# A change to a kernel

A Trainium2 kernel in raw Bass. Each change is traced through the code before it is run; then its result is given, and at the end why.

## The inputs

From the reference program:

~~~python
kernel_name = 'mk_macaron_d1_jaxref_r8_b98d78'
_drawn_inputs = setup_inputs
def setup_inputs(seed: int=0):
    np.random.seed(seed)
    _w = jnp.asarray
    def _L0_attn_setup():
        import jax, jax.numpy as jnp
        import numpy as np
        B, N, D = (2, 256, 128)
        H = 16
        HD = D // H
        NEG = -1e+30
        key = jax.random.key(seed)
        ks = jax.random.split(key, 6)
        s = 0.02
        return {'x': jax.random.normal(ks[0], (B, N, D), dtype=jnp.float32), 'Wq': jax.random.normal(ks[1], (D, D), dtype=jnp.float32) * s, 'Wk': jax.random.normal(ks[2], (D, D), dtype=jnp.float32) * s, 'Wv': jax.random.normal(ks[3], (D, D), dtype=jnp.float32) * s, 'Wo': jax.random.normal(ks[4], (D, D), dtype=jnp.float32) * s, 'Wf': jax.random.normal(ks[5], (D, H), dtype=jnp.float32) * s}
    _L0_attn_in = _L0_attn_setup()
    def _L0_ffn_setup():
        import jax, jax.numpy as jnp
        import numpy as np
        TOP_K = 2
        key = jax.random.key(seed)
        k1, k2, k3 = jax.random.split(key, 3)
        B, S, H, E = (4, 256, 128, 8)
        hidden_states = jax.random.normal(k1, (B, S, H), dtype=jnp.float32)
        Wg = jax.random.normal(k2, (H, E), dtype=jnp.float32) * H ** (-0.5)
        We = jax.random.normal(k3, (E, H, H), dtype=jnp.float32) * H ** (-0.5)
        be = jnp.zeros((E, H), dtype=jnp.float32)
        return {'hidden_states': hidden_states, 'Wg': Wg, 'We': We, 'be': be}
    _L0_ffn_in = _L0_ffn_setup()
    _d = {'L0_attn_x': _L0_attn_in['x'], 'L0_attn_Wq': _L0_attn_in['Wq'], 'L0_attn_Wk': _L0_attn_in['Wk'], 'L0_attn_Wv': _L0_attn_in['Wv'], 'L0_attn_Wo': _L0_attn_in['Wo'], 'L0_attn_Wf': _L0_attn_in['Wf'], 'L0_ffn_Wg': _L0_ffn_in['Wg'], 'L0_ffn_We': _L0_ffn_in['We'], 'L0_ffn_be': _L0_ffn_in['be']}
    _x0 = _d['L0_attn_x']
    _d['L0_attn_x'] = jax.random.normal(jax.random.fold_in(jax.random.key(seed), 1), (16, 256, 128), dtype=_x0.dtype)
    del _x0
    return _d
def setup_inputs(seed=0):
    import zlib
    import numpy as np
    out = dict(_drawn_inputs(seed))
    spreads = {'L0_ffn_be': (0.0, 0.1)}
    factors = {'L0_attn_Wq': 8.0, 'L0_attn_Wk': 8.0, 'L0_attn_Wf': 7.049}
    for name, (base, spread) in spreads.items():
        noise = np.random.default_rng([zlib.crc32(name.encode()), seed]).standard_normal(out[name].shape)
        drawn = base * np.exp(spread * noise) if base else spread * noise
        out[name] = jnp.asarray(drawn.astype(out[name].dtype))
    for name, factor in factors.items():
        out[name] = (out[name] * factor).astype(out[name].dtype)
    return out
~~~

## The kernel

This version passes the check below. Parts that the changes do not touch are left out, as marked.

~~~python
import concourse.bass as bass
from concourse import mybir
from contextlib import ExitStack
FP32 = mybir.dt.float32
FP32R = mybir.dt.float32r
BF16 = mybir.dt.bfloat16
U32 = mybir.dt.uint32
ALU = mybir.AluOpType
ACT = mybir.ActivationFunctionType
AX = mybir.AxisListType
P = 128
EPS = 1e-5
BANK = 512
def at_least(eng, sem, value):
    if isinstance(value, int) and value <= 0:
        return
    eng.wait_ge(sem, value)
def wait_apart(eng, sem, value, counted):
    eng.wait_ge(sem, value)
    eng.sem_inc(counted, 1)
def run_steps(eng, step, first, last, body, unroll, after=None):
    lo, hi = body
    for i in range(first, lo):
        step(i, i)
        if after is not None:
            after(i)
    with eng.Fori(0, (hi - lo) // unroll) as k:
        for part in range(unroll):
            step(k * unroll + (lo + part), lo + part)
    for i in range(hi, last):
        step(i, i)
def run_layers(eng, moe1, attention, moe2, groups, seqs, after=None):
    def moe_steps(part, first, last, after=None):
        run_steps(eng, lambda i, s: [part(i, s, k) for k in range(4)], first, last, (2, groups - 2), 2, after)
    def beside(order, i_attention, moe, i_moe):
        for at, which in enumerate(order):
            done = order[:at].count(which)
            if which == "a":
                attention(i_attention, i_attention, done)
            else:
                moe(i_moe, i_moe, done)
    moe_steps(moe1, -2, groups - 2, after)
# ... lines 43 to 49 left out
def constants(nc, ctx, w, c):
    sem = lambda name: ctx.enter_context(nc.semaphore(name))
# ... lines 52 to 54 left out
    E, D = c["E"], P
    def load_weights(sp):
        sp.dma_start(c["we"][:, :, :], w["We"].rearrange("e h d -> h e d")).then_inc(experts_in, 16)
        sp.dma_start(c["wg"][:, :], w["Wg"]).then_inc(experts_in, 16)
    def load_rest(sp):
        sp.wait_ge(zeroed, 1)
        for part in range(3):
            for q in range(4):
                row = 32 * part + q * E
                sp.dma_start(c["bias"][row:row + E, q * D:(q + 1) * D], w["be"]).then_inc(bias_in, 16)
        for name in ("Wq", "Wk", "Wv", "Wf"):
            sp.dma_start(c[name][:, :], w[name]).then_inc(small_in, 16)
        for half in range(2):
            sp.dma_start(c["Wo"][half * 64:(half + 1) * 64, :],
                         w["Wo"].rearrange("(g v r) d -> v g r d", g=4, v=2)[half]).then_inc(small_in, 16)
    def make(pool):
        nc.gpsimd.memset(c["minus_half"][:, :], -0.5).then_inc(pool_made, 1)
        nc.gpsimd.memset(c["ident"][:, :], 0.0).then_inc(filled, 1)
        nc.gpsimd.memset(c["bias"][:, :], 0.0).then_inc(zeroed, 1)
        pool.wait_ge(filled, 1)
        nc.gpsimd.affine_select(out=c["ident"][:, :], in_=c["ident"][:, :], compare_op=ALU.not_equal, fill=1.0,
                                base=0, pattern=[[-1, P]], channel_multiplier=1).then_inc(filled, 1)
        nc.gpsimd.iota(c["expert_no"][:, :], pattern=[[1, E]], base=0, channel_multiplier=0,
                       allow_small_or_imprecise_dtypes=True).then_inc(pool_made, 1)
        pool.wait_ge(pool_made, 2)
    def split_high(act):
        nc.scalar.preload_act_table_set("natural_log_exp_and_others")
        act.wait_ge(experts_in, 16 * 2)
        nc.scalar.activation(c["we_hi"][:, :], c["we"][:, :, :].rearrange("p e d -> p (e d)"), ACT.Copy).then_inc(split_hi, 1)
        nc.scalar.activation(c["wg_hi"][:, :], c["wg"][:, :], ACT.Copy).then_inc(split_hi, 1)
    def split_low(dve):
        dve.wait_ge(split_hi, 2)
        nc.vector.tensor_tensor(c["wg_lo"][:, :], c["wg"][:, :], c["wg_hi"][:, :].bitcast(FP32), ALU.subtract)
        nc.vector.tensor_tensor(c["we_lo"][:, :], c["we"][:, :, :].rearrange("p e d -> p (e d)"),
                                c["we_hi"][:, :].bitcast(FP32), ALU.subtract).then_inc(weights_split, 1)
        dve.wait_ge(pool_made, 2)
    def split_bias(dve):
        dve.wait_ge(bias_in, 16 * 12)
        nc.vector.tensor_copy(c["bias_split"][:, :], c["bias"][:, :]).then_inc(bias_hi, 1)
        dve.wait_ge(bias_hi, 1)
        nc.vector.tensor_tensor(c["bias_split"][64:96, :], c["bias"][64:96, :],
                                c["bias_split"][64:96, :].bitcast(FP32), ALU.subtract).then_inc(bias_hi, 1)
# ... lines 97 to 99 left out
def moe_tiles(nc, ctx, E, Q, D):
    sb = lambda name, shape, dt: ctx.enter_context(nc.sbuf_tensor("m_" + name, shape, dt))
# ... lines 102 to 127 left out
def moe_layer(nc, ctx, c, made, tiles, banks, x_all, tag, x_dram=None, out_dram=None, before=None):
    E, Q, G = c["E"], 4, x_all.shape[1] // 4
    D = P
    sem = lambda name: ctx.enter_context(nc.semaphore(tag + name))
# ... lines 132 to 152 left out
    CH = 8
    def load_group(sp, g):
        at_least(sp, x_in, g * 16)
        sp.dma_start(x_all[:, bass.ds(g * Q, Q), :],
                     x_dram[bass.ds(g * (Q * P), Q * P), :].rearrange("(q p) d -> p q d", p=P)).then_inc(x_in, 16)
    def store(sp):
        with sp.Fori(0, G) as g:
            sp.wait_ge(upper_used, g * Q + Q)
            sp.dma_start(out_dram[bass.ds(g * (Q * P), Q * P), :].rearrange("(q p) d -> p q d", p=P),
                         x_all[:, bass.ds(g * Q, Q), :]).then_inc(stored, 16)
        sp.wait_ge(stored, 16 * G)
    def gpsimd(pool):
        def add_upper(i, q):
            t = i * Q + q
            pool.wait_ge(high_used, t + 1)
            nc.gpsimd.tensor_tensor(pair[:, q % 2], scaled[:, q % 2, 0:2], scaled[:, q % 2, 2:4],
                                    ALU.add).then_inc(pair_done, 1)
            pool.wait_ge(pair_done, t + 1)
            at_least(pool, upper_used, t - 1)
            nc.gpsimd.tensor_tensor(upper[:, q % 2], pair[:, q % 2, 0], pair[:, q % 2, 1],
                                    ALU.add).then_inc(upper_done, 1)
        def rstd_of(n, b):
            wait_apart(pool, mom_done, n, pool_waited)
            nc.gpsimd.tensor_scalar(var_eps[:, b], moments[:, b, :, 1], EPS, None, ALU.add).then_inc(eps_done, 1)
            nc.gpsimd.tensor_scalar(neg_mean[:, b], moments[:, b, :, 0], -1.0, None, ALU.mult).then_inc(neg_done, 1)
            pool.wait_ge(eps_done, n)
            nc.gpsimd.tensor_tensor(rstd[:, b], var_eps[:, b], c["minus_half"][:, 0:Q],
                                    ALU.pow).then_inc(rstd_done, 1)
            pool.wait_ge(neg_done, n)
            pool.wait_ge(rstd_done, n)
            nc.gpsimd.tensor_tensor(shift[:, b], neg_mean[:, b], rstd[:, b], ALU.mult).then_inc(shift_done, 1)
        def part(i, s, q):
            N, B, b, n = s + 2 < G, 0 <= s, s % 2, i + 3
            if B:
                add_upper(i, q)
            if q == 0 and N and not (x_dram is not None and s == -1):
                rstd_of(n, b)
            if q == 0 and x_dram is not None and s == -2:
                rstd_of(2, 1)
        return part
    def scalar(act):
        def experts(i, s, q):
            t = i * Q + q
            act.wait_ge(y_ready, t + 1)
            at_least(act, pair_done, t - 1)
            for j in range(4):
                last = nc.scalar.activation(scaled[:, q % 2, j], y_high[q % 2][:, j * D:(j + 1) * D], ACT.Copy,
                                            scale=gates[:, s % 2, q, 4 + j:5 + j])
            last.then_inc(high_used, 1)
        def exp_gap(i):
            act.wait_ge(chain, (i + 1) * CH + 2)
            nc.scalar.activation(egap[:, :], gap[:, :], ACT.Exp).then_inc(egap_ready, 1)
        def part(i, s, q):
            b, n = s % 2, i + 3
            N, A, B = s + 2 < G, -1 <= s and s + 1 < G, 0 <= s
# ... lines 208 to 226 left out
    def vector(dve):
# ... lines 228 to 230 left out
        def expert(i, s, q, j):
            t = i * Q + q
            if j == 0:
                dve.wait_ge(y_ready, t + 1)
            else:
                dve.wait_ge(low_chain, t * 4 + j)
            nc.vector.scalar_tensor_tensor(out=lower[:, q % 2, j], in0=y_low[q % 2][:, j * D:(j + 1) * D],
                                           scalar=gates[:, s % 2, q, j:j + 1],
                                           in1=tile(t) if j == 0 else lower[:, q % 2, j - 1],
                                           op0=ALU.mult, op1=ALU.add).then_inc(low_chain, 1)
        def finish(t, q):
            dve.wait_ge(upper_done, t + 1)
            dve.wait_ge(low_chain, t * 4 + 4)
            nc.vector.tensor_tensor(tile(t), lower[:, q % 2, 3], upper[:, q % 2], ALU.add).then_inc(upper_used, 1)
        def after_link(n, k):
            dve.wait_ge(chain, (n - 1) * CH + k)
        def first_groups():
            for g in range(2):
                dve.wait_ge(x_in, (g + 1) * 16)
                for k in range(Q):
                    last = nc.vector.bn_stats(stats[:, k], tile(g * Q + k))
                last.then_inc(stat_done, 1)
                dve.wait_ge(stat_done, g + 1)
                for k in range(Q):
                    last = nc.vector.bn_aggr(moments[:, g, k], stats[:, k])
                last.then_inc(mom_done, 1)
                dve.wait_ge(mom_done, g + 1)
        def part(i, s, q):
            N, A, B = s + 2 < G, -1 <= s and s + 1 < G, 0 <= s
# ... lines 260 to 267 left out
            if q == 0 and N and not early:
                if x_dram is not None:
                    dve.wait_ge(x_in, m * 16)
                else:
                    dve.wait_ge(before["x_done"], 2 * m)
                for k in range(Q):
# ... lines 274 to 293 left out
            if q == 2 and A:
# ... lines 295 to 297 left out
                dve.wait_ge(egap_ready, n)
                nc.vector.tensor_scalar(denom[:, :], egap[:, :], 2.0, 2.0, ALU.mult, ALU.add).then_inc(chain, 1)
            if q == 3 and A:
                after_link(n, 6)
# ... lines 302 to 326 left out
            if q == 2 and A:
                after_link(n, 4)
                nc.vector.tensor_tensor(g12[:, 1], egap[:, :], g12[:, 0], ALU.mult).then_inc(chain, 1)
            if B:
                expert(i, s, q, 3)
            if q == 2 and A:
                after_link(n, 5)
                nc.vector.tensor_tensor(hot[:, :, :, :], hot[:, :, :, :],
                                        g12[:, :, :].unsqueeze(3).broadcast_to([P, 2, Q, E]), ALU.mult).then_inc(chain, 1)
            if q == 3 and s == G - 1:
                finish(G * Q - 1, 1)
        return part
    def tensor(pe):
        def experts(i, s, q):
            t = i * Q + q
            b = s % 2
            at_least(pe, low_chain, (t - 1) * 4)
            at_least(pe, high_used, t - 1)
            hi, lo = xt_hi[:, b, q * P:(q + 1) * P], xt_lo[:, b, q * P:(q + 1) * P]
            H = 4 * D
            for k, (x_part, w_part) in enumerate(((hi, c["we_hi"]), (hi, c["we_lo"]), (lo, c["we_hi"]))):
                nc.tensor.matmul(y_low[q % 2][:, :], x_part, w_part[:, 0:H], start=k == 0, stop=k == 2)
                last = nc.tensor.matmul(y_high[q % 2][:, :], x_part, w_part[:, H:2 * H], start=k == 0, stop=k == 2)
            last.then_inc(y_ready, 1)
        def part(i, s, q):
            a, n = (s + 1) % 2, i + 2
            N, A, B = s + 2 < G, -1 <= s and s + 1 < G, 0 <= s
# ... lines 354 to 381 left out
            if q == 3 and N:
                pe.wait_ge(xn_done, i + 3)
                if B:
                    pe.wait_ge(bias_added, i + 1)
                else:
                    at_least(pe, lo_ready, n)
                for k in range(Q):
# ... lines 389 to 393 left out
def attention_layer(nc, ctx, c, made, banks, x_all, S_LEN, before):
    H, D = c["H"], P
    NSEQ = x_all.shape[1] // 2
    HD = D // H
    NG, NU = 4, H // 4
    HW = 16
    ROWS = 3 * HD + 2
    KR = NG * ROWS
    KM = KR + 2
    KD = KM + 3
    SCALE = float(HD) ** -0.5
    N = S_LEN
    sb = lambda name, shape, dt: ctx.enter_context(nc.sbuf_tensor("a_" + name, shape, dt))
    sem = lambda name: ctx.enter_context(nc.semaphore("a_" + name))
    stats = sb("stats", [P, 2, 6], FP32)
    moments = sb("moments", [P, 2, 2], FP32)
    var_eps = sb("var_eps", [P, 2], FP32)
    rstd = sb("rstd", [P, 2], FP32)
    xn = sb("xn", [P, 2, D], FP32)
    xt = sb("xt", [P, N], FP32)
    f = sb("f", [H, N], FP32)
    neg_abs = sb("neg_abs", [H, N], FP32)
    exp_f = sb("exp_f", [H, N], FP32)
    log_f = sb("log_f", [H, N], FP32)
    log_sig = sb("log_sig", [H, N], FP32)
    neg_c = sb("neg_c", [H, N], FP32)
    c_parts = sb("c_parts", [H, 2, N], FP32R)
    wq_dgu = sb("wq_dgu", [P, D], FP32)
    wk_dgu = sb("wk_dgu", [P, D], FP32)
    ones_row = sb("ones_row", [H, N], FP32)
    zero_row = sb("zero_row", [P, N], FP32)
    ones_r = sb("ones_r", [2, NU * N], FP32R)
    q_parts = sb("q_parts", [P, 2, N], FP32R)
    k_parts = sb("k_parts", [P, 2, N], FP32R)
    q_rows = [sb(f"q_rows{b}", [KD, H, N], FP32R) for b in range(3)]
    k_rows = [sb(f"k_rows{b}", [KD, NU, N], FP32R) for b in range(3)]
    q_dense = sb("q_dense", [KR, NU, P], FP32R)
    k_heads = sb("k_heads", [KR, H, P], FP32R)
    v_sb = [sb(f"v{b}", [P, 2 * H // 2, 3, HW], FP32) for b in range(3)]
    neg_max = sb("neg_max", [P, 2, H], FP32)
    max_parts = sb("max_parts", [P, 2, 2, H], FP32R)
    max_t = [sb(f"max_t{t}", [2 * H, P], FP32R) for t in range(2)]
    weights = [sb(f"weights{n}", [P, 8, P], FP32) for n in range(6)]
    out_t = sb("out_t", [P, 2, 2 * P], FP32)
    recip = sb("recip", [P, 2, H], FP32)
    attn = sb("attn", [P, 2, H, HD], FP32)
    attn_t = sb("attn_t", [P, N], FP32)
    ident16 = sb("ident16", [P, P], BF16)
    mask16 = sb("mask16", [P, 4, P], BF16)
    later_q = sb("later_q", [3, 2, P], FP32)
    later_k = sb("later_k", [3, 2, P], FP32)
    score_bank = banks[0:2]
    wt_bank = banks[2:4]
    out_bank = banks[4:6]
    side_bank = banks[6]
    proj_bank = banks[7]
    q_ps, k_ps = proj_bank[:, 0:N], proj_bank[:, N:2 * N]
    set_up, zeroed, ones_in, v_zeroed = sem("set_up"), sem("zeroed"), sem("ones_in"), sem("v_zeroed")
    stat_done, mom_done, eps_done = sem("stat_done"), sem("mom_done"), sem("eps_done")
    rstd_done, xn_done = sem("rstd_done"), sem("xn_done")
    xt_ready, xt_copied = sem("xt_ready"), sem("xt_copied")
    f_ready, f_copied, neg_abs_done = sem("f_ready"), sem("f_copied"), sem("neg_abs_done")
    exp_done, log_done, log_sig_done = sem("exp_done"), sem("log_done"), sem("log_sig_done")
    c_done, c_hi_done, c_lo_done = sem("c_done"), sem("c_hi_done"), sem("c_lo_done")
    qk_ready, qk_hi_done, qk_lo_done = sem("qk_ready"), sem("qk_hi_done"), sem("qk_lo_done")
    v_ready, v_copied = sem("v_ready"), sem("v_copied")
    rows_in, direct_in, dense_set = sem("rows_in"), sem("direct_in"), sem("dense_set")
    scores_ready, max_done = sem("scores_ready"), sem("max_done")
    max_hi_done, max_split = sem("max_hi_done"), sem("max_split")
    max_t_ready, max_copied = sem("max_t_ready"), sem("max_copied")
    max_in = [sem("max_in0"), sem("max_in1")]
    wt_ready, wt_exp, wt_causal, av_done = sem("wt_ready"), sem("wt_exp"), sem("wt_causal"), sem("av_done")
    later_set, zero_set = sem("later_set"), sem("zero_set")
    out_copied, turned_ready = sem("out_copied"), sem("turned_ready")
    recip_done, attn_done = sem("recip_done"), sem("attn_done")
    attn_t_ready, attn_t_copied = sem("attn_t_ready"), sem("attn_t_copied")
    proj_ready, proj_added = sem("proj_ready"), sem("proj_added")
    dve_waited, sp_waited, pool_waited = sem("dve_waited"), sem("sp_waited"), sem("pool_waited")
    k_stored, q_stored, c_stored, w_ordered = sem("k_stored"), sem("q_stored"), sem("c_stored"), sem("w_ordered")
    LOADS = NG + 1
    raw = lambda tile: tile[(slice(None),) * len(tile.shape)].bitcast(FP32)
    q_dram = nc.dram_tensor("q_stage", (3, 3 * HD, NG, NU, N), FP32, kind="Internal").ap()
    k_dram = nc.dram_tensor("k_stage", (3, ROWS, NG, NU, N), FP32, kind="Internal").ap()
    f_part = lambda s: 2 if s >= 0 else 3
    def constant_rows(sp):
        sp.wait_ge(zeroed, 4)
        ones = ones_r[:, :].bitcast(FP32).rearrange("r (u n) -> r u n", u=NU)
        for b in range(3):
            for g in range(NG):
                sp.dma_start(raw(q_rows[b])[NG * 3 * HD + g:KR:NG, NU * g:NU * (g + 1), :], ones).then_inc(ones_in, 16)
            sp.dma_start(raw(k_rows[b])[KR:KM, :, :], ones).then_inc(ones_in, 16)
        sp.wait_ge(dense_set, 2)
        sp.wait_ge(later_set, 5)
        for b in range(3):
            sp.dma_start(raw(q_rows[b])[KM:KD, :, :], later_q[:, :, :].rearrange("a t n -> a (t n)").unsqueeze(1)
                         .broadcast_to([3, H, N])).then_inc(ones_in, 16)
            sp.dma_start(raw(k_rows[b])[KM:KD, :, :], later_k[:, :, :].rearrange("a t n -> a (t n)").unsqueeze(1)
                         .broadcast_to([3, NU, N])).then_inc(ones_in, 16)
    def sync(sp):
        def step(i, s):
            if 0 <= s + 1 < NSEQ:
                b, n = (s + 1) % 3, i + 2
                if 0 <= s:
                    wait_apart(sp, scores_ready, i * 12 + 1, sp_waited)
                at_least(sp, wt_ready, (i - 1) * 12)
                sp.wait_ge(q_stored, n * 16 * 3)
                def load_direct():
                    sp.dma_start(raw(q_dense)[0:NG * 3 * HD, :, :],
                                 q_dram[b, :, :, :, 0:P].rearrange("r g u n -> (r g) u n")).then_inc(direct_in, 16)
                    sp.wait_ge(k_stored, n * 16 * 3)
                    sp.wait_ge(c_stored, n * 16 * 2)
                    for g in range(NG):
                        sp.dma_start(raw(k_heads)[g:KR:NG, NU * g:NU * (g + 1), :],
                                     k_dram[b, :, g, :, 0:P]).then_inc(direct_in, 16)
                if s < 0:
                    load_direct()
                for g in range(NG):
                    sp.dma_start(raw(q_rows[b])[g:NG * 3 * HD:NG, NU * g:NU * (g + 1), :],
                                 q_dram[b, :, g]).then_inc(rows_in, 16)
                wait_apart(sp, k_stored, n * 16 * 3, sp_waited)
                sp.wait_ge(c_stored, n * 16 * 2)
                sp.dma_start(raw(k_rows[b])[0:KR, :, :], k_dram[b].rearrange("r g u n -> (r g) u n")).then_inc(rows_in, 16)
                if 0 <= s:
                    sp.wait_ge(scores_ready, i * 12 + 4)
                    load_direct()
            if 0 <= s + 2 < NSEQ:
                b, n = (s + 2) % 3, i + 3
                sp.wait_ge(qk_lo_done, n * 2)
                for r, part in enumerate((0, 1, 0)):
                    sp.dma_start(k_dram[b, r * HD:(r + 1) * HD].rearrange("d g u n -> (d g u) n"),
                                 raw(k_parts)[:, part, :]).then_inc(k_stored, 16)
                for r, part in enumerate((0, 0, 1)):
                    sp.dma_start(q_dram[b, r * HD:(r + 1) * HD].rearrange("d g u n -> (d g u) n"),
                                 raw(q_parts)[:, part, :]).then_inc(q_stored, 16)
                sp.wait_ge(c_lo_done, n)
                for part in range(2):
                    sp.dma_start(k_dram[b, 3 * HD + part].rearrange("g u n -> (g u) n"), raw(c_parts)[:, part, :]).then_inc(c_stored, 16)
        run_steps(sp, step, -2, NSEQ + 2, (2, 2 + (NSEQ - 4) // 3 * 3), 3)
    def set_up_rows(pool, b):
        nc.gpsimd.memset(q_rows[b][:, :, :].bitcast(U32), 0).then_inc(zeroed, 1)
    def zero_rows(act, b):
        act.wait_ge(zero_set, 1)
        nc.scalar.activation(q_rows[b][:, :, :], zero_row[0:KD, :].unsqueeze(1).broadcast_to([KD, H, N]),
                             ACT.Copy).then_inc(zeroed, 1)
    def set_up_zero(pool):
        nc.gpsimd.memset(zero_row[:, :], 0.0).then_inc(zero_set, 1)
    def set_up_dense(pool):
        nc.gpsimd.memset(raw(q_dense), 1.0).then_inc(dense_set, 1)
        nc.gpsimd.memset(k_heads[:, :, :].bitcast(U32), 0).then_inc(dense_set, 1)
    def set_up_columns(pool):
        for b in range(3):
            nc.gpsimd.memset(v_sb[b][:, :, :, :], 0.0).then_inc(v_zeroed, 1)
            pool.wait_ge(v_zeroed, b + 1)
            nc.gpsimd.memset(v_sb[b][:, :, 0:3:2, HD:HD + 1], 1.0)
    def set_up_masks(pool):
        nc.gpsimd.memset(ones_r[:, :].bitcast(FP32), 1.0).then_inc(zeroed, 1)
        nc.gpsimd.memset(ones_row[:, :], 1.0)
        nc.gpsimd.memset(ident16[:, :], 0.0)
        nc.gpsimd.memset(later_q[:, :, :], 0.0).then_inc(later_set, 1)
        nc.gpsimd.memset(later_k[:, :, :], 1.0).then_inc(later_set, 1)
        nc.gpsimd.memset(mask16[:, :, :], 0.0).then_inc(set_up, 1)
        pool.wait_ge(set_up, 1)
        nc.gpsimd.affine_select(out=ident16[:, :], in_=ident16[:, :], compare_op=ALU.not_equal, fill=1.0,
                                base=0, pattern=[[-1, P]], channel_multiplier=1)
        pool.wait_ge(later_set, 2)
        nc.gpsimd.affine_select(out=later_q[:, :, :], in_=later_q[:, :, :], compare_op=ALU.is_ge, fill=-1e30,
                                base=-32, pattern=[[0, 2], [1, P]], channel_multiplier=-32).then_inc(later_set, 1)
        nc.gpsimd.affine_select(out=later_k[:, :, :], in_=later_k[:, :, :], compare_op=ALU.is_ge, fill=0.0,
                                base=-32, pattern=[[0, 2], [1, P]], channel_multiplier=-32).then_inc(later_set, 1)
        pool.wait_ge(later_set, 4)
        nc.gpsimd.affine_select(out=later_k[:, :, :], in_=later_k[:, :, :], compare_op=ALU.is_ge, fill=0.0,
                                base=63, pattern=[[0, 2], [-1, P]], channel_multiplier=32).then_inc(later_set, 1)
        nc.gpsimd.affine_select(out=mask16[:, :, :], in_=mask16[:, :, :], compare_op=ALU.is_ge, fill=-1e30,
                                base=0, pattern=[[0, 4], [-1, P]], channel_multiplier=1).then_inc(set_up, 1)
        pool.wait_ge(set_up, 2)
    def gpsimd(pool):
        def causal(i, s, k):
            wait_apart(pool, wt_exp, i * 12 + 2 * k + 2, pool_waited)
            heads = slice(0, 8) if k < 2 else slice(4, 8)
            diagonal = weights[k][:, heads, :]
            nc.gpsimd.affine_select(out=diagonal, in_=diagonal, compare_op=ALU.is_ge, fill=0.0, base=0,
                                    pattern=[[0, heads.stop - heads.start], [1, P]],
                                    channel_multiplier=-1).then_inc(wt_causal, 1)
        def rstd_of(n):
            pool.wait_ge(eps_done, n)
            nc.gpsimd.tensor_tensor(rstd[:, :], var_eps[:, :], c["minus_half"][:, 0:2], ALU.pow).then_inc(rstd_done, 1)
        def split_max(i, s, t):
            wait_apart(pool, max_done, i * 12 + (12 if t else 4), pool_waited)
            nc.gpsimd.tensor_tensor(max_parts[:, t, 0], neg_max[:, t], zero_row[:, 0:H], ALU.add).then_inc(max_hi_done, 1)
            pool.wait_ge(max_hi_done, i * 2 + t + 1)
            nc.gpsimd.tensor_tensor(max_parts[:, t, 1], neg_max[:, t], max_parts[:, t, 0].bitcast(FP32),
                                    ALU.subtract).then_inc(max_split, 1)
        def part(i, s, j):
            if j == 2 and 0 <= s < NSEQ:
                split_max(i, s, 0)
            if j == 5 and 0 <= s < NSEQ:
                split_max(i, s, 1)
            if 0 <= s - 1 < NSEQ:
                causal(i - 1, s - 1, j)
            if s == -2 and j == 0:
                rstd_of(i + 3)
            if j == 3 and 0 <= s + 3 < NSEQ:
                rstd_of(i + 4)
            if j == 5 and 0 <= s + 2 < NSEQ:
                n = i + 3
                pool.wait_ge(c_done, n)
                at_least(pool, c_stored, (n - 1) * 16 * 2)
                nc.gpsimd.tensor_tensor(c_parts[:, 0], neg_c[:, :], zero_row[0:H, :], ALU.add).then_inc(c_hi_done, 1)
                pool.wait_ge(c_hi_done, n)
                nc.gpsimd.tensor_tensor(c_parts[:, 1], neg_c[:, :], c_parts[:, 0].bitcast(FP32), ALU.subtract).then_inc(c_lo_done, 1)
        return part
    def order_columns(act):
        act.wait_ge(made["small_in"], 16 * 6)
        for ordered, name in ((wq_dgu, "Wq"), (wk_dgu, "Wk")):
            nc.scalar.activation(ordered[:, :].rearrange("p (d g u) -> p d g u", g=NG, u=NU),
                                 c[name][:, :].rearrange("p (g u d) -> p d g u", g=NG, u=NU), ACT.Copy).then_inc(w_ordered, 1)
    def scalar(act):
        def copy_max(i, s, t):
            act.wait_ge(max_t_ready, i * 2 + t + 1)
            at_least(act, max_in[t], i * 16 * 2)
            nc.scalar.activation(max_t[t][:, :], side_bank[0:2 * H, 0:P], ACT.Copy).then_inc(max_copied, 1)
        def send_max(i, s, t):
            act.wait_ge(max_copied, i * 2 + t + 1)
            for k in range(2):
                act.dma_start(raw(q_rows[s % 3])[KR + k:KR + k + 1, :, t * P:(t + 1) * P],
                              raw(max_t[t])[k * H:(k + 1) * H, :]).then_inc(max_in[t], 16)
        def exp(i, s, n):
            act.wait_ge(wt_ready, i * 12 + n + 1)
            if n % 2 == 0:
                at_least(act, av_done, i * 6 + n // 2 - 5)
            half = 4 * (n % 2)
            nc.scalar.activation(weights[n // 2][:, half:half + 4, :].rearrange("p h n -> p (h n)"),
                                 wt_bank[n % 2][:, :], ACT.Exp).then_inc(wt_exp, 1)
        def copy_out(i, s, t):
            act.wait_ge(av_done, i * 6 + (6 if t else 2))
            nc.scalar.activation(out_t[:, t], out_bank[t][:, 0:2 * P], ACT.Copy).then_inc(out_copied, 1)
        def part(i, s, j):
            S, X, T = 0 <= s < NSEQ, 0 <= s - 1 < NSEQ, 0 <= s - 2 < NSEQ
            V, F, n = 0 <= s + 1 < NSEQ, 0 <= s + 2 < NSEQ, i + 3
            if j == 0 and X:
                copy_max(i - 1, s - 1, 1)
            if j == 2 and V:
                act.wait_ge(v_ready, i + 2)
                at_least(act, av_done, (i - 1) * 6)
                nc.scalar.activation(v_sb[(s + 1) % 3][:, :, 0:3:2, 0:HD],
                                     side_bank[:, 0:2 * D].rearrange("p (n w d) -> p n w d", w=2, d=HD),
                                     ACT.Copy).then_inc(v_copied, 1)
            if j == 3 and S:
                copy_max(i, s, 0)
            if j == f_part(s) + (1 if s >= 0 else 0) and F:
                act.wait_ge(f_ready, n)
                nc.scalar.activation(f[:, :], proj_bank[0:H, 0:N], ACT.Copy).then_inc(f_copied, 1)
            if j == f_part(s) + 2 and F:
                act.wait_ge(qk_ready, n)
                at_least(act, q_stored, (n - 1) * 16 * 3)
                at_least(act, k_stored, (n - 1) * 16 * 3)
                nc.scalar.activation(q_parts[:, 0, :], q_ps, ACT.Copy, scale=SCALE)
                nc.scalar.activation(k_parts[:, 0, :], k_ps, ACT.Copy).then_inc(qk_hi_done, 1)
            if j == 2 and F:
                act.wait_ge(xt_ready, n)
                nc.scalar.activation(xt[:, :], proj_bank[:, 0:N], ACT.Copy).then_inc(xt_copied, 1)
            if X:
                exp(i - 1, s - 1, 2 * j)
            if j == 0 and X:
                send_max(i - 1, s - 1, 1)
            if j == 3 and S:
                send_max(i, s, 0)
            if X:
                exp(i - 1, s - 1, 2 * j + 1)
            if j == 4 and X:
                copy_out(i - 1, s - 1, 0)
            if j == 2 and T:
                copy_out(i - 2, s - 2, 1)
            if j == f_part(s) + 2 and F:
                act.wait_ge(neg_abs_done, n)
                nc.scalar.activation(exp_f[:, :], neg_abs[:, :], ACT.Exp).then_inc(exp_done, 1)
                act.wait_ge(exp_done, n)
                nc.scalar.activation(log_f[:, :], exp_f[:, :], ACT.Ln, bias=1.0).then_inc(log_done, 1)
            if j == 4 and T:
                act.wait_ge(attn_t_ready, i - 1)
                nc.scalar.activation(attn_t[:, :], side_bank[:, 0:N], ACT.Copy).then_inc(attn_t_copied, 1)
        return part
    def vector(dve):
        def tile(t):
            return x_all[:, bass.ds(t, 1), :].rearrange("p a d -> p (a d)")
        def row_max(i, s, p):
            dve.wait_ge(scores_ready, i * 12 + p + 1)
            t, heads = (0, slice(p, H, NU)) if p < 4 else (1, slice(2 * (p - 4), 2 * (p - 3)))
            nc.vector.tensor_reduce(neg_max[:, t, heads],
                                    score_bank[p % 2][:, :].rearrange("p (h n) -> p h n", n=(t + 1) * P),
                                    AX.X, ALU.max, negate=True).then_inc(max_done, 1)
        def statistics(q, n):
            for t in range(2):
                last = nc.vector.bn_stats(stats[:, t], tile(q * 2 + t))
            last.then_inc(stat_done, 1)
            wait_apart(dve, stat_done, n, dve_waited)
            for t in range(2):
                last = nc.vector.bn_aggr(moments[:, t], stats[:, t])
            last.then_inc(mom_done, 1)
            dve.wait_ge(mom_done, n)
            nc.vector.tensor_scalar(var_eps[:, :], moments[:, :, 1], EPS, None, ALU.add).then_inc(eps_done, 1)
        def normalised(q, n):
            dve.wait_ge(rstd_done, n)
            for t in range(2):
                last = nc.vector.tensor_scalar(xn[:, t], tile(q * 2 + t), moments[:, t, 0:1], rstd[:, t:t + 1],
                                               ALU.subtract, ALU.mult)
            last.then_inc(xn_done, 1)
        def normalise(i, s, t):
            dve.wait_ge(turned_ready, i * 2 + t + 1)
            out = out_bank[t][:, 0:2 * P].rearrange("p (n r) -> p n r", r=HW)
            nc.vector.reciprocal(recip[:, t], out[:, :, HD]).then_inc(recip_done, 1)
            dve.wait_ge(recip_done, i * 2 + t + 1)
            nc.vector.tensor_tensor(attn[:, t], out[:, :, 0:HD],
                                    recip[:, t].unsqueeze(2).broadcast_to([P, H, HD]), ALU.mult).then_inc(attn_done, 1)
        def part(i, s, j):
            S, X, T, F = 0 <= s < NSEQ, 0 <= s - 1 < NSEQ, 0 <= s - 2 < NSEQ, 0 <= s + 2 < NSEQ
            n = i + 3
            if S:
                row_max(i, s, 2 * j)
            if S:
                row_max(i, s, 2 * j + 1)
            if s == -2 and j == 0:
                dve.wait_ge(before["tiles_done"], 2)
                statistics(i + 2, n)
            if s == -2 and j == 1:
                normalised(i + 2, n)
            if j == 3 and 0 <= s + 3 < NSEQ:
                if s <= 0:
                    dve.wait_ge(before["tiles_done"], 2 * (s + 4) if s < 0 else 2 * NSEQ)
                statistics(i + 3, n + 1)
            if j == f_part(s) + 1 and F:
                dve.wait_ge(f_copied, n)
                nc.vector.scalar_tensor_tensor(out=neg_abs[:, :], in0=f[:, :], scalar=-1.0, in1=f[:, :],
                                               op0=ALU.mult, op1=ALU.min).then_inc(neg_abs_done, 1)
            if j == 4 and 0 <= s + 3 < NSEQ:
                wait_apart(dve, xt_ready, n, dve_waited)
                normalised(i + 3, n + 1)
            if j == 3 and T:
                normalise(i - 2, s - 2, 1)
            if j == f_part(s) + 2 and F:
                dve.wait_ge(qk_hi_done, n)
                nc.vector.scalar_tensor_tensor(out=q_parts[:, 1, :], in0=q_ps, scalar=SCALE,
                                               in1=q_parts[:, 0, :].bitcast(FP32), op0=ALU.mult, op1=ALU.subtract).then_inc(qk_lo_done, 1)
                nc.vector.tensor_tensor(k_parts[:, 1, :], k_ps, k_parts[:, 0, :].bitcast(FP32),
                                        ALU.subtract).then_inc(qk_lo_done, 1)
            if j == 5 and F:
                dve.wait_ge(log_done, n)
                nc.vector.scalar_tensor_tensor(out=log_sig[:, :], in0=f[:, :], scalar=0.0, in1=log_f[:, :],
                                               op0=ALU.min, op1=ALU.subtract).then_inc(log_sig_done, 1)
                dve.wait_ge(log_sig_done, n)
                at_least(dve, c_lo_done, n - 1)
                nc.vector.tensor_tensor_scan(neg_c[:, :], ones_row[:, :], log_sig[:, :], 0.0,
                                             ALU.mult, ALU.subtract).then_inc(c_done, 1)
            if j == 5 and X:
                normalise(i - 1, s - 1, 0)
            if j == 5 and T:
                dve.wait_ge(proj_ready, i - 1)
                pair = x_all[:, bass.ds((i - 2) * 2, 2), :].rearrange("p t d -> p (t d)")
                nc.vector.tensor_tensor(pair, pair, side_bank[:, 0:2 * D], ALU.add).then_inc(proj_added, 1)
        return part
    def tensor(pe):
        def scores(i, s, p):
            at_least(pe, max_done, i * 12 + p - 1)
            b, bank = s % 3, score_bank[p % 2]
            t, heads = (0, 4) if p < 4 else (1, 2)
            keys = (t + 1) * P
            if t == 0:
                nc.tensor.matmul(bank[:, :], q_dense[:, p, :], k_heads[:, p:H:NU, :], start=True, stop=False,
                                 skip_group_check=True)
            else:
                for n in range(heads):
                    h = 2 * (p - 4) + n
                    nc.tensor.matmul(bank[:, n * keys:(n + 1) * keys], q_rows[b][0:KR, h, P:N],
                                     k_rows[b][0:KR, h % NU, :], start=n == 0, stop=False, skip_group_check=True)
            own = bank[:, :].rearrange("p (h n) -> p h n", h=heads)[:, :, keys - P:keys]
            nc.tensor.matmul(own, ident16[:, :], mask16[:, 0:heads, :], start=False, stop=True,
                             skip_group_check=True).then_inc(scores_ready, 1)
        def turned_scores(i, s, n):
            if n == 0:
                pe.wait_ge(max_in[0], (i + 1) * 16 * 2)
            if n == 4:
                pe.wait_ge(max_in[1], (i + 1) * 16 * 2)
            at_least(pe, wt_exp, i * 12 + n - 1)
            b, bank = s % 3, wt_bank[n % 2]
            t, u, jt = (0, n, 0) if n < 4 else (1, (n - 4) // 2, n % 2)
            rows = KD if jt == t else KM
            nc.tensor.matmul(bank[:, :], k_rows[b][0:rows, u, jt * P:(jt + 1) * P],
                             q_rows[b][0:rows, u:H:NU, t * P:(t + 1) * P], start=True, stop=True).then_inc(wt_ready, 1)
        def times_v(i, s, k):
            pe.wait_ge(wt_exp, i * 12 + 2 * k + 2)
            pe.wait_ge(wt_causal, i * 6 + k + 1)
            if k == 0:
                at_least(pe, attn_done, i * 2 - 1)
            if k == 2:
                at_least(pe, attn_done, i * 2)
            b, w = s % 3, weights[k]
            for half in range(2):
                for g in range(NG):
                    u, t, jt = (2 * k + half, 0, 0) if k < 2 else (k - 2, 1, half)
                    last = nc.tensor.matmul(out_bank[t][32 * g:32 * (g + 1), u // 2 * P:(u // 2 + 1) * P],
                                            v_sb[b][:, jt * H // 2 + 2 * g + u // 2, u % 2:u % 2 + 2, :].rearrange("p a c -> p (a c)"),
                                            w[:, 4 * half + g, :], start=jt == 0 and u == 0, stop=jt == t and u % 2 == 1,
                                            skip_group_check=True)
            last.then_inc(av_done, 1)
        def turn_out(i, s, t):
            pe.wait_ge(out_copied, i * 2 + t + 1)
            for u in range(2):
                last = nc.tensor.transpose(out_bank[t][:, u * P:(u + 1) * P], out_t[:, t, u * P:(u + 1) * P], c["ident"][:, :])
            last.then_inc(turned_ready, 1)
        def turn_max(i, s, t):
            pe.wait_ge(max_split, i * 2 + t + 1)
            nc.tensor.transpose(side_bank[0:2 * H, 0:P], max_parts[:, t].rearrange("p k h -> p (k h)").bitcast(FP32),
                                c["ident"][:, :]).then_inc(max_t_ready, 1)
        def part(i, s, j):
            S, X, T = 0 <= s < NSEQ, 0 <= s - 1 < NSEQ, 0 <= s - 2 < NSEQ
            V, F, n = 0 <= s + 1 < NSEQ, 0 <= s + 2 < NSEQ, i + 3
            if s == -2 and j == 0:
                pe.wait_ge(w_ordered, 2)
            if s == 0 and j == 0:
                pe.wait_ge(set_up, 2)
                pe.wait_ge(ones_in, 16 * 3 * (NG + 3))
                pe.wait_ge(before["low_chain"], 4 * (2 * NSEQ - 1))
                pe.wait_ge(before["high_used"], 2 * NSEQ - 1)
            if j == 0 and S:
                pe.wait_ge(rows_in, (i + 1) * 16 * LOADS)
                pe.wait_ge(direct_in, (i + 1) * 16 * (NG + 1))
            if S:
                scores(i, s, 2 * j)
                scores(i, s, 2 * j + 1)
            if j == 0 and X:
                pe.wait_ge(max_copied, (i - 1) * 2 + 1)
                at_least(pe, proj_added, i - 2)
                turn_max(i - 1, s - 1, 1)
            if j == 1 and V:
                if X:
                    pe.wait_ge(max_copied, i * 2)
                else:
                    at_least(pe, v_copied, i + 1)
                for t in range(2):
                    last = nc.tensor.matmul(side_bank[:, t * D:(t + 1) * D], xt[:, t * P:(t + 1) * P], c["Wv"][:, :],
                                            start=True, stop=True)
                last.then_inc(v_ready, 1)
            if j == 2 and F:
                at_least(pe, qk_lo_done, (n - 1) * 2)
                pe.wait_ge(xn_done, n)
                for t in range(2):
                    last = nc.tensor.transpose(proj_bank[:, t * P:(t + 1) * P], xn[:, t], c["ident"][:, :])
                last.then_inc(xt_ready, 1)
            if j == 3 and S:
                if V:
                    pe.wait_ge(v_copied, i + 2)
                else:
                    pe.wait_ge(max_copied, i * 2)
                turn_max(i, s, 0)
            if X:
                turned_scores(i - 1, s - 1, 2 * j)
                turned_scores(i - 1, s - 1, 2 * j + 1)
            if j == 3 and T:
                turn_out(i - 2, s - 2, 1)
            if j == 5 and X:
                turn_out(i - 1, s - 1, 0)
            if j == 4 and T:
                if S:
                    pe.wait_ge(max_copied, i * 2 + 1)
                elif X:
                    pe.wait_ge(max_copied, i * 2)
                else:
                    pe.wait_ge(proj_added, i - 2)
                pe.wait_ge(attn_done, (i - 1) * 2)
                for t in range(2):
                    last = nc.tensor.transpose(side_bank[:, t * P:(t + 1) * P],
                                               attn[:, t].rearrange("p h d -> p (h d)"), c["ident"][:, :])
                last.then_inc(attn_t_ready, 1)
            if j == 5 and T:
                pe.wait_ge(attn_t_copied, i - 1)
                for t in range(2):
                    last = nc.tensor.matmul(side_bank[:, t * D:(t + 1) * D], attn_t[:, t * P:(t + 1) * P], c["Wo"][:, :],
                                            start=True, stop=True)
                last.then_inc(proj_ready, 1)
            if j == 1 and T:
                times_v(i - 2, s - 2, 4)
                times_v(i - 2, s - 2, 5)
            if (j == 3 or j == 5) and X:
                times_v(i - 1, s - 1, j - 3)
                times_v(i - 1, s - 1, j - 2)
            if j == f_part(s) and F:
                pe.wait_ge(xt_copied, n)
                nc.tensor.matmul(proj_bank[0:H, 0:N], c["Wf"][:, :], xt[:, :], start=True, stop=True).then_inc(f_ready, 1)
            if j == f_part(s) + 1 and F:
                pe.wait_ge(f_copied, n)
                nc.tensor.matmul(q_ps, wq_dgu[:, :], xt[:, :], start=True, stop=True)
                nc.tensor.matmul(k_ps, wk_dgu[:, :], xt[:, :], start=True, stop=True).then_inc(qk_ready, 1)
        return part
    return dict(constant_rows=constant_rows, sync=sync, set_up_rows=set_up_rows, zero_rows=zero_rows, set_up_zero=set_up_zero, set_up_dense=set_up_dense,
                set_up_columns=set_up_columns, set_up_masks=set_up_masks,
                order_columns=order_columns, gpsimd=gpsimd, scalar=scalar, vector=vector, tensor=tensor,
                x_done=proj_added, attn_done=attn_done, wt_exp=wt_exp)
def program(nc, x, Wq, Wk, Wv, Wo, Wf, Wg, We, be, out):
    B, N, D = x.shape
    H, E = Wf.shape[1], Wg.shape[1]
    T = B * N // P
    x_rows = x.rearrange("b n d -> (b n) d")
    out_rows = out.rearrange("b n d -> (b n) d")
    with ExitStack() as ctx:
        sb = lambda name, shape, dt: ctx.enter_context(nc.sbuf_tensor(name, shape, dt))
        banks = [ctx.enter_context(nc.psum_tensor(f"bank{i}", [P, BANK], FP32)) for i in range(8)]
        x_all = sb("x_all", [P, T, D], FP32)
        c = {
            "E": E, "H": H,
            "we": sb("we", [P, E, D], FP32), "wg": sb("wg", [P, E], FP32),
            "Wq": sb("wq", [P, D], FP32), "Wk": sb("wk", [P, D], FP32), "Wv": sb("wv", [P, D], FP32),
            "Wo": sb("wo", [P, D], FP32), "Wf": sb("wf", [P, H], FP32),
            "we_hi": sb("we_hi", [P, E * D], FP32R), "we_lo": sb("we_lo", [P, E * D], FP32R),
            "wg_hi": sb("wg_hi", [P, E], FP32R), "wg_lo": sb("wg_lo", [P, E], FP32R),
            "bias": sb("bias", [96, 4 * D], FP32), "bias_split": sb("bias_split", [96, 4 * D], FP32R),
            "ident": sb("ident", [P, P], FP32), "expert_no": sb("expert_no", [P, E], FP32),
            "minus_half": sb("minus_half", [P, 4], FP32),
        }
        w = {"Wq": Wq, "Wk": Wk, "Wv": Wv, "Wo": Wo, "Wf": Wf, "Wg": Wg, "We": We, "be": be}
        made = constants(nc, ctx, w, c)
        Q, G = 4, T // 4
        tiles = moe_tiles(nc, ctx, E, Q, D)
        moe1 = moe_layer(nc, ctx, c, made, tiles, banks, x_all, "m1_", x_dram=x_rows)
# ... lines 917 to 921 left out
        def _(sp):
            moe1["load_group"](sp, 0)
            made["load_weights"](sp)
            moe1["load_group"](sp, 1)
            made["load_rest"](sp)
            with sp.Fori(2, G) as g:
                moe1["load_group"](sp, g)
            attention["constant_rows"](sp)
            attention["sync"](sp)
            moe2["store"](sp)
        @block.gpsimd
        def _(pool):
            made["make"](pool)
            attention["set_up_zero"](pool)
            attention["set_up_rows"](pool, 0)
            def after(i):
                if i == -2:
                    attention["set_up_rows"](pool, 1)
                    attention["set_up_columns"](pool)
                    attention["set_up_dense"](pool)
                if i == -1:
                    attention["set_up_masks"](pool)
            run_layers(pool, moe1["gpsimd"](pool), attention["gpsimd"](pool), moe2["gpsimd"](pool), G, B, after)
        @block.scalar
        def _(act):
            made["split_high"](act)
            def after(i):
                if i == -2:
                    attention["zero_rows"](act, 2)
                if i == -1:
                    attention["order_columns"](act)
            run_layers(act, moe1["scalar"](act), attention["scalar"](act), moe2["scalar"](act), G, B, after)
        @block.vector
        def _(dve):
            run_layers(dve, moe1["vector"](dve), attention["vector"](dve), moe2["vector"](dve), G, B)
        @block.tensor
        def _(pe):
            run_layers(pe, moe1["tensor"](pe), attention["tensor"](pe), moe2["tensor"](pe), G, B)
_INS = ["L0_attn_x", "L0_attn_Wq", "L0_attn_Wk", "L0_attn_Wv", "L0_attn_Wo", "L0_attn_Wf",
        "L0_ffn_Wg", "L0_ffn_We", "L0_ffn_be"]
def kernel(**inputs):
# ... lines 963 to 968 left out
    for name in _INS:
        a = _np.ascontiguousarray(inputs[name])
        arrays[f"in_{name}"] = a
        args.append(nc.dram_tensor(f"in_{name}", a.shape, _mybir.dt.from_np(a.dtype), kind="ExternalInput").ap())
    x = arrays["in_L0_attn_x"]
    args.append(nc.dram_tensor("out_x", x.shape, _mybir.dt.from_np(x.dtype), kind="ExternalOutput").ap())
# ... lines 975 to 978 left out
~~~

## The check

Each version is built for the chip and then run in the instruction-level simulator with its race detector on. The run must end, and the outputs must be finite and agree with the reference within bounds. A version can fail by a data race, a semaphore race, a deadlock, NaN or inf, wrong values, a read of memory that it has not written, or a refusal by the build. The simulator fills memory that was never written with NaN and refuses most reads of bytes that still belong to an earlier tile.

## Change 1, to the kernel above

~~~diff
--- before.py
+++ after.py
@@ -717,14 +717,14 @@
                 statistics(i + 2, n)
             if s == -2 and j == 1:
                 normalised(i + 2, n)
+            if j == f_part(s) + (1 if s >= 0 else 0) and F:
+                dve.wait_ge(f_copied, n)
+                nc.vector.scalar_tensor_tensor(out=neg_abs[:, :], in0=f[:, :], scalar=-1.0, in1=f[:, :],
+                                               op0=ALU.mult, op1=ALU.min).then_inc(neg_abs_done, 1)
             if j == 3 and 0 <= s + 3 < NSEQ:
                 if s <= 0:
                     dve.wait_ge(before["tiles_done"], 2 * (s + 4) if s < 0 else 2 * NSEQ)
                 statistics(i + 3, n + 1)
-            if j == f_part(s) + 1 and F:
-                dve.wait_ge(f_copied, n)
-                nc.vector.scalar_tensor_tensor(out=neg_abs[:, :], in0=f[:, :], scalar=-1.0, in1=f[:, :],
-                                               op0=ALU.mult, op1=ALU.min).then_inc(neg_abs_done, 1)
             if j == 4 and 0 <= s + 3 < NSEQ:
                 wait_apart(dve, xt_ready, n, dve_waited)
                 normalised(i + 3, n + 1)
@@ -815,8 +815,9 @@
                 pe.wait_ge(before["low_chain"], 4 * (2 * NSEQ - 1))
                 pe.wait_ge(before["high_used"], 2 * NSEQ - 1)
             if j == 0 and S:
+                pe.wait_ge(direct_in, (i + 1) * 16 * (NG + 1))
+            if j == 2 and S:
                 pe.wait_ge(rows_in, (i + 1) * 16 * LOADS)
-                pe.wait_ge(direct_in, (i + 1) * 16 * (NG + 1))
             if S:
                 scores(i, s, 2 * j)
                 scores(i, s, 2 * j + 1)
~~~

### Trace

1. Hunk 1, `attention_layer` vector `part`: the `neg_abs` block (wait `f_copied`, read `f`, write `neg_abs`, increment `neg_abs_done`) moves ahead of `statistics`. Its slot goes from `j == f_part(s) + 1` to j = 3 for every s. For s >= 0 that is the same j, earlier in it; for s < 0 it was j = 4.
   Hunk 2, tensor `part`: `pe.wait_ge(rows_in, (i + 1) * 16 * LOADS)` moves from j = 0 to j = 2. The `direct_in` wait stays at j = 0. LOADS = 5, so the values are 80, 160 and so on. The buffers concerned are `q_rows` and `k_rows`.

2. Hunk 1, can the earlier wait form a cycle? At s = -2 (n = 1) PE transposes at j = 2 after `xn_done` 1, which VectorE gives at j = 1. ACT copies `xt` at j = 2. PE runs the Wf matmul at j = 3, and ACT copies `f` at j = 3. None of these needs `statistics(i + 3, n + 1)`, which now follows.
   At s >= 0, Wf is at j = 2. Before ACT's `f` copy at j = 3 stands `copy_max(i, s, 0)`, which needs `turn_max`, which needs `max_split`, which needs `max_done` i*12+4 from VectorE's j = 1. PE's scores 6 and 7, ahead of `turn_max`, need at most `max_done` i*12+6, from `row_max` at j = 2. No printed line closes a loop; the interleaving order in `run_layers` is partly left out.

3. Hunk 1, data: does the new `neg_abs` overwrite a value that ACT still reads? VectorE waited for `log_done` n-1 before the previous `log_sig`, and ACT sent it after `exp_done` n-1, the read of the old `neg_abs`. The read of `f` sits behind `f_copied` n. Operands are unchanged and start at partition 0. `statistics` only gains an earlier wait. Hunk 1 holds.

4. Hunk 2, which scores read the rows? For p < 4 (j = 0, 1) the operands are `q_dense[:, p, :]` and `k_heads[:, p:H:NU, :]`, covered by `direct_in` 80(i+1). For p >= 4, from j = 2, they are `q_rows[b]` and `k_rows[b]`, and the moved wait precedes `scores(i, s, 4)`. `turned_scores` uses rows of s-1, whose wait was in the previous step. By position, each reader has its wait in front.

5. Is that wait still an exact one? Its count must be reachable only by loads of sequences up to s. SP issues the five loads for s+1 in step s, after `wait_apart(sp, scores_ready, i * 12 + 1, sp_waited)`. Formerly PE passed `rows_in` at j = 0 before the matmuls that give `scores_ready` i*12+1, so the next loads came after the wait.
   Now `scores_ready` i*12+1 comes from p = 0 at j = 0, before the wait at j = 2.

6. Numbers for the first trip, s = 0, i = 0: SP at s = -1 issues `load_direct`, then the row loads of sequence 0 (to raise `rows_in` to 80). PE passes `direct_in` 80 and does p = 0; `scores_ready` reaches 1. SP at s = 0 can then issue four `q_rows[1]` loads and the `k_rows[1]` load on the same `rows_in`, while PE has not yet waited for 80. Increments of sequence 1 can fill the 80 in place of one of sequence 0, unless SP is known to be ordered after sequence 0's increments.

7. Does another SP wait settle sequence 0's loads first? Between the groups stand, among others, `q_stored`, `k_stored`, `c_stored` and, in later trips, `wt_ready`; these count stores and matmuls, none counts `rows_in`. SP's `direct_in` loads are other DMAs. The Trainium skill, on DMA, says completion is not FIFO per issuing engine and that two in-flight DMAs sharing a semaphore can satisfy a wait early. So queue order alone does not order the increments of `rows_in`.

8. A middle trip, s = 5: SP's loads for 6 may start after `scores_ready` i*12+1, with PE's wait for 80(i+1) still ahead; same hole. At the last, s = NSEQ-1, no next load exists, so only that step is exact.

9. DRAM staging: SP stores sequence s+2 into slot (s+2)%3, last read by the loads for s-1. PE's `rows_in` wait in step s-1 precedes `scores_ready` i*12+1. That reuse remains covered on the count, if the count were sound.

10. Weighing: hunk 1 is sound on the printed lines. Hunk 2 lets sequence s+1's `rows_in` increments run unordered with the wait for sequence s. The following reads of `q_rows` and `k_rows` are thereby possibly unordered too, but that follows from the wait being ambiguous, which is met first. In practice the older loads would mostly finish early, so values would probably be right. The forecast is a semaphore race on `rows_in`.

Verdict before the run: it fails with a semaphore race (chance of passing: 7 in 100).

### Result

The version failed with a semaphore race.

~~~text
SemaphoreRace: SP (I-164) increments semaphore 163:a_rows_in from 80 to 96 and is not ordered after PE (I-5632)'s wait for it >= 80, which can be met by SP (I-143) (incremented it to 16), SP (I-144) (incremented it to 32), SP (I-145) (incremented it to 48), SP (I-146) (incremented it to 64), SP (I-150) (incremented it to 80) and also by SP (I-144) (incremented it to 32), SP (I-145) (incremented it to 48), SP (I-146) (incremented it to 64), SP (I-150) (incremented it to 80) and this update: on hardware the wait may pass after either.
~~~

## Trying a fix

Steps 5 and 6 found it: I-5632 is PE's moved wait for 80, I-143 to I-146 and I-150 load sequence 0, and I-164, raising 80 to 96, loads sequence 1. SP must await the first score behind that wait, p = 4, hence `scores_ready` i*12+5.

~~~diff
--- before.py
+++ after.py
@@ -495,5 +495,5 @@
                 b, n = (s + 1) % 3, i + 2
                 if 0 <= s:
-                    wait_apart(sp, scores_ready, i * 12 + 1, sp_waited)
+                    wait_apart(sp, scores_ready, i * 12 + 5, sp_waited)
                 at_least(sp, wt_ready, (i - 1) * 12)
                 sp.wait_ge(q_stored, n * 16 * 3)
~~~

PE passes `rows_in` before p = 4, and only then can `scores_ready` reach i*12+5, so every later row increment is ordered behind the wait. The new risk is a cycle: p = 4 needs the rows already issued and `max_done` i*12+3, not the next loads, and its other printed predecessors need only stores of earlier SP steps. The wait for i*12+4 becomes redundant. The left-out interleaving and hunk 1 carry the remaining risk. Chance of passing: 90 in 100.

The patched version passed the check.

The run confirms that `scores_ready` i*12+5 orders the next row loads behind PE's moved wait, and that no cycle arises in the simulator; the patched version was not run on a chip. It cures the fault and keeps both hunks. It gives up the overlap of those row loads with scores p = 1 to 4. The direct loads now also stand behind i*12+5, though i*12+4 suffices for them. Hunk 1 was not tested alone.

One clause of the try is too narrow: what stands ahead of p = 4 needs more than stores. PE's `direct_in` wait before p = 0 needs the direct loads of the previous SP step, and at s = 0 PE also waits for `ones_in`. SP issues all of these before its wait for i*12+5, so they close no cycle.

## Why change 1 failed

The rule: on a semaphore raised only by DMAs, an increment that a wait does not count must be ordered after that wait, or after the increments that it counted. Before the change PE's `rows_in` wait stood in front of the p = 0 matmul, so the signal that released SP's next loads could not come before it.

The Trainium skill says DMA completion is not FIFO per issuing engine, and reports stale data when two DMAs in flight share a semaphore.

The trace in hindsight. The forecast was right, by the real cause. Steps 5 and 6 decided it, and both hold. Step 7 rightly refused SP's queue order alone as a defence against the semaphore race.

Step 2 rested partly on left-out lines of `run_layers`. The patched version keeps the hunk 1 order and ends, which settles that doubt for the simulator. Step 10's "values would probably be right" is a guess that no run shows.

To carry over. When a consumer's wait on a shared DMA semaphore moves later, check that the next increments of that semaphore are still ordered after the moved wait, as by a releasing signal that is raised only behind it, or else after the increments that the wait counts.
